# Four-stage transformer: landmark, local and causal attention, then mixture of experts

A Trainium2 kernel in Tile, and a series of changes to it. Each change is traced through the code, then its result is given.

`Net` keeps the input tokens `x` in SBUF as `NT` blocks of 128 tokens, two blocks for each of `B` batches, and the stages `landmark`, `local`, `causal` and `experts` work on them in turn. TensorE does the projections, scores, transposes and products into PSUM; ScalarE does exponentials and copies, VectorE reductions and normalisation, and GpSimd masks and SBUF elementwise work. PSUM is handed out as two-bank tiles by `psum2` (tag `big`, two slots) and one-bank tiles by `psum1` (tag `one`, four slots), eight banks in all. In `landmark`, a first loop over the batches collects column sums of the landmark kernel in `cs` to get one scale `inv_c`; then each batch runs six steps of an iterative inverse in `iterate` and is closed by `finish`. Tile derives every semaphore from the tile accesses, and a tile's slot is handed on only after its last reader.

## The inputs

The reference program's inputs, by name, type and shape:

~~~text
L0_attn_x: float32 [16, 256, 128]
L0_attn_Wq: float32 [128, 128]
L0_attn_bq: float32 [128]
L0_attn_Wk: float32 [128, 128]
L0_attn_bk: float32 [128]
L0_attn_Wv: float32 [128, 128]
L0_attn_bv: float32 [128]
L0_ffn_wqkv: float32 [2, 128, 1536]
L0_ffn_q_scale: float32 [2, 64]
L0_ffn_k_scale: float32 [2, 64]
L0_ffn_wo: float32 [2, 512, 128]
L0_ffn_ln_g: float32 [2, 128]
L0_ffn_ln_b: float32 [2, 128]
L0_ffn_w1: float32 [2, 128, 682]
L0_ffn_b1: float32 [2, 682]
L0_ffn_w2: float32 [2, 341, 128]
L0_ffn_b2: float32 [2, 128]
L1_attn_W_kqv: float32 [128, 384]
L1_attn_m: float32 [16, 1, 1]
L1_ffn_Wg: float32 [8, 128]
L1_ffn_bg: float32 [8]
L1_ffn_W1: float32 [8, 64, 128]
L1_ffn_W2: float32 [8, 128, 64]
~~~

## The kernel

This version passes the check below. Parts that the changes do not touch are left out, as marked.

~~~python
import math
from contextlib import ExitStack
import concourse.bass as bass
import concourse.tile as tile
from concourse import bass_isa, mybir
from concourse._compat import with_exitstack
from concourse.masks import make_identity
FP = mybir.dt.float32
U32 = mybir.dt.uint32
I32 = mybir.dt.int32
AF = mybir.ActivationFunctionType
ALU = mybir.AluOpType
AX = mybir.AxisListType
P = 128
NEG = -1e30
LOWEST = -3e38
STAGES = ("landmark", "local", "causal", "experts")
def bc(ap, shape):
    return ap.to_broadcast(shape)
class Net:
    def __init__(self, tc, ctx, x, out):
        self.tc, self.nc, self.out = tc, tc.nc, out
        nc = self.nc
        self.NT = x.shape[0] * x.shape[1] // P
        self.B = x.shape[0]
        self.turn = 0
        self.const = ctx.enter_context(tc.tile_pool(name="const", bufs=1))
        self.small = ctx.enter_context(tc.tile_pool(name="small", bufs=4))
        self.big = ctx.enter_context(tc.tile_pool(name="big", bufs=2, space=bass.MemoryType.PSUM))
        self.one = ctx.enter_context(tc.tile_pool(name="one", bufs=4, space=bass.MemoryType.PSUM))
        self.x = self.const.tile([P, self.NT, P], FP, name="x")
        xt = x.flatten_outer_dims().rearrange("(t p) c -> p t c", p=P)
        for b in range(self.B):
            eng = nc.sync if b % 2 == 0 else nc.scalar
            eng.dma_start(out=self.x[:, 2 * b : 2 * b + 2, :], in_=xt[:, 2 * b : 2 * b + 2, :])
        self.ident = self.const.tile([P, P], FP, name="ident")
        make_identity(nc, self.ident)
        self.eps = self.const.tile([P, 1], FP, name="eps")
        nc.gpsimd.memset(self.eps, 1e-5)
    def psum2(self):
        return self.big.tile([P, 2, 512], FP, tag="big", name="ps2")
    def psum1(self):
        return self.one.tile([P, 512], FP, tag="one", name="ps1")
    def evac(self, out, in_):
        self.turn += 1
        if self.turn % 2:
            self.nc.scalar.copy(out, in_)
        else:
            self.nc.vector.tensor_copy(out, in_)
    def transpose(self, out, in_):
        n = in_.shape[0]
        self.nc.tensor.transpose(out, in_, self.ident[:n, :n])
    def load(self, pool, name, ap, shape, eng=None):
        t = pool.tile(shape, FP, name=name)
        (eng or self.nc.sync).dma_start(out=t, in_=ap)
        return t
    def load_rows(self, pool, name, ap, n):
        t = pool.tile([P, n], FP, name=name)
        self.nc.gpsimd.dma_start(out=t, in_=ap.partition_broadcast(P))
        return t
    def stats(self, mv, parts):
        nc = self.nc
        st = self.small.tile([P, len(parts), 6], FP, tag="bnst", name="bnst")
        for i, part in enumerate(parts):
            nc.vector.bn_stats(st[:, i, :], part)
        nc.vector.bn_aggr(mv, st.rearrange("p a b -> p (a b)"))
    def rstd(self, pool, mv, name):
        nc = self.nc
        r = pool.tile([P, self.NT], FP, name=name)
        nc.scalar.activation(r, mv[:, :, 1], AF.Sqrt, bias=self.eps)
        nc.vector.reciprocal(r, r)
        return r
    def ln(self, pool, name):
        mv = pool.tile([P, self.NT, 2], FP, name=f"mv_{name}")
        for t in range(self.NT):
            self.stats(mv[:, t, :], [self.x[:, t, :]])
        return mv, self.rstd(pool, mv, f"rs_{name}")
    def normal(self, out, in_, mv, rs, t):
        self.nc.vector.tensor_scalar(
            out, in_, mv[:, t, 0:1], rs[:, t : t + 1], ALU.subtract, ALU.mult
        )
    def ln_transposed(self, pool, work, name):
        mv, rs = self.ln(pool, name)
        hT = pool.tile([P, self.NT * P], FP, name=f"hT_{name}")
        for t0 in range(0, self.NT, 4):
            n = min(4, self.NT - t0)
            ps = self.psum1()
            for k in range(n):
                h = work.tile([P, P], FP, tag="lnh", name="lnh")
                self.normal(h, self.x[:, t0 + k, :], mv, rs, t0 + k)
                self.transpose(ps[:, k * P : (k + 1) * P], h)
            self.evac(hT[:, t0 * P : (t0 + n) * P], ps[:, : n * P])
        return hT
    def add_ln(self, pool, o, name, last=False):
        nc = self.nc
        mv = pool.tile([P, self.NT, 2], FP, name=f"omv_{name}")
        for t in range(self.NT):
            self.stats(mv[:, t, :], [o[:, t, :]])
# ... lines 99 to 106 left out
    def heads_t(self, pool, tag, w, rhs, n, scale, bias, bufs):
        nc = self.nc
        ps = self.psum2() if n > P else self.psum1()
        flat = ps.rearrange("p a b -> p (a b)") if n > P else ps
        for g in range(4):
# ... lines 112 to 114 left out
        t = pool.tile([P, 4, n], FP, tag=tag, name=tag, bufs=bufs)
# ... lines 116 to 118 left out
        else:
            nc.vector.scalar_tensor_tensor(
                t, got, scale, bc(bias.unsqueeze(2), [P, 4, n]), ALU.mult, ALU.add
            )
        return t
    def values(self, pool, hT, w, b, bias, bufs):
        nc = self.nc
        ps = self.psum1()
        va = pool.tile([P, 2, 16, 9], FP, tag="va", name="va", bufs=bufs)
        nc.gpsimd.memset(va[:, :, :, 8:9], 1.0)
        for t in range(2):
# ... lines 130 to 137 left out
            if bias is None:
                nc.scalar.copy(va[:, t, :, 0:8], got)
            else:
                nc.vector.tensor_tensor(
                    va[:, t, :, 0:8], got, bias.rearrange("p (h d) -> p h d", d=8), ALU.add
                )
        return va
    def landmark(self, wq, bq, wk, bk, wv, bv):
        nc, tc, NT, B = self.nc, self.tc, self.NT, self.B
        SC = 1.0 / math.sqrt(math.sqrt(8.0))
        with ExitStack() as ctx:
            keep = ctx.enter_context(tc.tile_pool(name="lm_keep", bufs=1))
            work = ctx.enter_context(tc.tile_pool(name="lm_work", bufs=2))
            wqs = self.load(keep, "wqs", wq, [P, 4, P])
            wks = self.load(keep, "wks", wk, [P, 4, P], nc.scalar)
            wvs = self.load(keep, "wvs", wv, [P, P])
            bqs = self.load(keep, "bqs", bq, [P, 4])
            bks = self.load(keep, "bks", bk, [P, 4])
            bvs = self.load_rows(keep, "bvs", bv, P)
            nc.vector.tensor_scalar(bqs, bqs, SC, None, ALU.mult)
            nc.vector.tensor_scalar(bks, bks, SC, None, ALU.mult)
            eyes = {}
            for v in (7.0, 15.0, 3.25):
                eyes[v] = keep.tile([P, P], FP, name=f"eye{int(v)}")
                nc.gpsimd.tensor_scalar(eyes[v], self.ident, v, None, ALU.mult)
            hT = self.ln_transposed(keep, work, "lm")
            hlT = keep.tile([P, NT * 64], FP, name="hlT")
            pairs = hT.rearrange("c (m s) -> c m s", s=2)
# ... lines 166 to 168 left out
            o = keep.tile([P, NT, P], FP, name="lm_o")
            def landmarks(b):
                rhs = hlT[:, b * P : (b + 1) * P]
                ql = self.heads_t(work, "ql", wqs, rhs, P, 0.5 * SC, bqs, 2)
                kl = self.heads_t(work, "kl", wks, rhs, P, 0.5 * SC, bks, 2)
                return ql, kl
            def head(i):
                return 4 * (i % 4) + i // 4
            def score(ps, lhs, rhs, r, g0, n, m0=0):
                width = rhs.shape[2]
                for g in range(g0, g0 + n):
                    for jj in range(2):
                        p0 = 32 * (2 * r + jj)
                        nc.tensor.matmul(
                            ps[:, jj, (g - g0) * width : (g - g0 + 1) * width],
                            lhsT=lhs[p0 : p0 + 8, g, m0 : m0 + P],
                            rhs=rhs[p0 : p0 + 8, g, :],
                            start=True,
                            stop=True,
                        )
            def exponentials(tag, ps, n, width, sums=None):
                nm = self.small.tile([P, 2 * n], FP, tag=f"nm{n}", name="nm")
                flat = ps.rearrange("p j c -> p (j c)").rearrange("p (i c) -> p i c", c=width)
                nc.vector.tensor_reduce(nm, flat, AX.X, ALU.max, negate=True)
                e = work.tile([P, 2 * n, width], FP, tag=tag, name=tag)
                for i in range(2 * n):
                    nc.scalar.activation(
                        e[:, i, :],
                        flat[:, i, :],
                        AF.Exp,
                        bias=nm[:, i : i + 1],
                        accum_out=None if sums is None else sums[:, i : i + 1],
                    )
                return e
            def kernel_2(ql, kl, r):
                ps = self.psum2()
                score(ps, ql, kl, r, 0, 4)
                sums = self.small.tile([P, 8], FP, tag="sums", name="sums")
                e = exponentials("e2", ps, 4, P, sums)
                nc.vector.reciprocal(sums, sums)
                return e, sums
            cs = self.psum1()
            for b in range(B):
                ql, kl = landmarks(b)
                for r in range(2):
                    e, inv = kernel_2(ql, kl, r)
                    for i in range(8):
                        at = b * 16 + r * 8 + i
                        nc.tensor.matmul(
                            cs[:, at : at + 1],
                            lhsT=e[:, i, :],
                            rhs=inv[:, i : i + 1],
                            start=True,
                            stop=True,
                        )
            cm = keep.tile([P, 1], FP, name="cm")
            nc.vector.tensor_reduce(cm, cs[:, : B * 16], AX.X, ALU.max)
            inv_c = keep.tile([P, 1], FP, name="inv_c")
            nc.gpsimd.partition_all_reduce(inv_c, cm, P, bass_isa.ReduceOp.max)
            nc.vector.reciprocal(inv_c, inv_c)
            def front(b):
# ... lines 230 to 235 left out
                for r in range(2):
                    e, inv = kernel_2(ql, kl, r)
                    k = work.tile([P, 8, P], FP, tag="k2", name="k2", bufs=4)
                    nc.gpsimd.tensor_tensor(
                        k, e, bc(inv.unsqueeze(2), [P, 8, P]), ALU.mult
                    )
                    pt = self.psum2()
                    ptf = pt.rearrange("p j c -> p (j c)")
                    for i in range(8):
                        self.transpose(ptf[:, i * P : (i + 1) * P], k[:, i, :])
                    kt = work.tile([P, 8, P], FP, tag="k2t", name="k2t")
                    nc.scalar.copy(kt.rearrange("p i m -> p (i m)"), ptf)
                    k2.append(k)
                    k2t.append(kt)
                yps = self.psum1()
                yv = yps[:, :144].rearrange("p (i d) -> p i d", d=9)
                for r in range(2):
                    for gh in range(2):
                        ps = self.psum2()
                        score(ps, ql, kp, r, 2 * gh, 2)
                        e = exponentials("e3", ps, 2, 256)
                        pt = self.psum2()
                        ptf = pt.rearrange("p j c -> p (j c)")
                        for i in range(4):
# ... lines 260 to 262 left out
                        et = work.tile([P, 8, P], FP, tag="e3t", name="e3t")
# ... lines 264 to 274 left out
                yinv = self.small.tile([P, 16], FP, tag="yinv", name="yinv")
                nc.vector.reciprocal(yinv, yv[:, :, 8])
                y = work.tile([P, 16, 8], FP, tag="y", name="y", bufs=3)
                nc.vector.tensor_tensor(
                    y, yv[:, :, 0:8], bc(yinv.unsqueeze(2), [P, 16, 8]), ALU.mult
                )
                return qp, kl, k2, k2t, y
            def kernel_1(qp, kl):
                e1t = {}
                for t in range(2):
                    for r in range(2):
                        ps = self.psum2()
                        score(ps, qp, kl, r, 0, 4, t * P)
                        e = exponentials("e1", ps, 4, P)
                        pt = self.psum2()
                        ptf = pt.rearrange("p j c -> p (j c)")
                        for i in range(8):
                            self.transpose(ptf[:, i * P : (i + 1) * P], e[:, i, :])
                        et = work.tile([P, 8, P], FP, tag="e1t", name="e1t", bufs=4)
                        self.evac(et.rearrange("p i m -> p (i m)"), ptf)
                        e1t[t, r] = et
                return e1t
            def iterate(k2t, y):
                A = []
                for q in range(4):
                    ps = self.psum1()
                    for k in range(4):
                        kt = k2t[q // 2][:, 4 * (q % 2) + k, :]
                        nc.tensor.matmul(
                            ps[:, k * P : (k + 1) * P], lhsT=kt, rhs=kt, start=True, stop=True
                        )
                    a = work.tile([P, 4, P], FP, tag="A", name="A", bufs=6)
                    nc.scalar.activation(
                        a.rearrange("p k m -> p (k m)"), ps, AF.Copy, scale=inv_c
                    )
                    A.append(a)
                def product(lhs, rhs):
                    ps = self.psum1()
                    for k in range(4):
                        nc.tensor.matmul(
                            ps[:, k * P : (k + 1) * P],
                            lhsT=lhs[:, k, :],
                            rhs=rhs[:, k, :],
                            start=True,
                            stop=True,
                        )
                    return ps.rearrange("p (k m) -> p k m", k=4)
                def eye(v):
                    return bc(eyes[v].unsqueeze(1), [P, 4, P])
                for it in range(6):
                    t2, C = [], []
                    for q in range(4):
                        t1 = work.tile([P, 4, P], FP, tag="t1", name="t1", bufs=4)
                        nc.gpsimd.tensor_tensor(t1, eye(7.0), A[q], ALU.subtract)
                        got = product(A[q], t1)
                        t = work.tile([P, 4, P], FP, tag="t2", name="t2", bufs=4)
# ... lines 331 to 334 left out
                    for q in range(4):
                        got = product(A[q], t2[q])
                        c = work.tile([P, 4, P], FP, tag="C", name="C", bufs=5)
                        nc.vector.scalar_tensor_tensor(
                            c, got, -0.25, eye(3.25), ALU.mult, ALU.add
                        )
                        C.append(c)
                    if it < 5:
                        for q in range(4):
                            got = product(A[q], C[q])
                            A[q] = work.tile([P, 4, P], FP, tag="A", name="A", bufs=6)
                            nc.scalar.copy(A[q], got)
                    ps = self.psum1()
                    for i in range(16):
                        nc.tensor.matmul(
                            ps[:, i * 8 : (i + 1) * 8],
                            lhsT=C[i // 4][:, i % 4, :],
                            rhs=y[:, i, :],
                            start=True,
                            stop=True,
                        )
                    y = work.tile([P, 16, 8], FP, tag="y", name="y", bufs=3)
                    nc.scalar.copy(y.rearrange("p i d -> p (i d)"), ps[:, :P])
                return y
            def finish(b, k2, y, e1t):
                ps = self.psum1()
                for i in range(16):
                    nc.tensor.matmul(
                        ps[:, i * 8 : (i + 1) * 8],
                        lhsT=k2[i // 8][:, i % 8, :],
                        rhs=y[:, i, :],
                        start=True,
                        stop=True,
                    )
                u = work.tile([P, 16, 9], FP, tag="u", name="u")
                nc.gpsimd.memset(u[:, :, 8:9], 1.0)
                nc.vector.tensor_scalar(
                    u[:, :, 0:8],
                    ps[:, :P].rearrange("p (i d) -> p i d", d=8),
                    inv_c,
                    None,
                    ALU.mult,
                )
                for t in range(2):
                    ps = self.psum1()
                    for i in range(16):
                        at = head(i) * 9
                        nc.tensor.matmul(
                            ps[:, at : at + 9],
                            lhsT=e1t[t, i // 8][:, i % 8, :],
                            rhs=u[:, i, :],
                            start=True,
                            stop=True,
                        )
                    self.heads_out(o[:, 2 * b + t, :], ps)
            qp, kl, k2, k2t, y = front(0)
            for b in range(B):
# ... lines 392 to 395 left out
                if ahead:
                    qp, kl, k2, k2t, y = ahead
            self.add_ln(keep, o, "lm")
    def heads_out(self, o, ps):
        nc = self.nc
        v = ps[:, :144].rearrange("p (h d) -> p h d", d=9)
        inv = self.small.tile([P, 16], FP, tag="oinv", name="oinv")
        nc.vector.reciprocal(inv, v[:, :, 8])
        nc.vector.tensor_tensor(
            o.rearrange("p (h d) -> p h d", d=8),
            v[:, :, 0:8],
            bc(inv.unsqueeze(2), [P, 16, 8]),
            ALU.mult,
        )
    def local(self, wqkv, qs, ks, wo, lg, lb, w1, b1, w2, b2, rot):
        nc, tc, NT, B = self.nc, self.tc, self.NT, self.B
        HID = w2.shape[1]
        CH = [(c, min(P, HID - c)) for c in range(0, HID, P)]
        with ExitStack() as ctx:
            keep = ctx.enter_context(tc.tile_pool(name="lo_keep", bufs=1))
            W = []
            rots = self.load(keep, "rots", rot.rearrange("a (t p) d -> p a t d", p=P), [P, 4, 2, 64])
            ones = keep.tile([1, P], FP, name="ones")
            nc.gpsimd.memset(ones, 1.0)
            for l in range(2):
                w = {}
                w["qkv"] = self.load(keep, f"wqkv{l}", wqkv[l], [P, 1536])
                w["wo"] = self.load(
                    keep, f"wo{l}", wo[l].rearrange("(k p) c -> p k c", p=P), [P, 4, P], nc.scalar
                )
                w["w1"] = self.load(keep, f"w1{l}", w1[l], [P, 2 * HID], nc.scalar)
                w["w2"] = keep.tile([P, len(CH), P], FP, name=f"w2{l}")
                w["b1"] = keep.tile([P, 2, len(CH)], FP, name=f"b1{l}")
# ... lines 429 to 438 left out
                for s, (name, sc, mul) in enumerate((("q", qs, 8.0), ("k", ks, 1.0))):
                    row = self.load_rows(keep, f"{name}s{l}", sc[l], 64)
                    t = keep.tile([P, 2, 2, 64], FP, name=f"rot{name}{l}")
# ... lines 442 to 454 left out
            for n, shift in ((128, 0), (192, 64)):
                m = keep.tile([P, n], FP, name=f"mask{n}")
# ... lines 457 to 466 left out
            z = keep.tile([P, NT, P], FP, name="z")
            mv, rs = self.ln(keep, "lo")
            for t in range(NT):
                self.normal(z[:, t, :], self.x[:, t, :], mv, rs, t)
            for l in range(2):
                self.local_attention(z, W[l], masks)
                self.local_ffn(z, W[l], CH, ones, HID)
            self.add_ln(keep, z, "lo")
    def local_attention(self, z, w, masks):
        nc, tc, B = self.nc, self.tc, self.B
        G = 2
        with ExitStack() as ctx:
            proj = ctx.enter_context(tc.tile_pool(name="la_proj", bufs=2 * G))
            work = ctx.enter_context(tc.tile_pool(name="la_work", bufs=2))
            def project(b, ss, bb):
                ps = self.psum1()
                for t in range(2):
                    self.transpose(ps[:, t * P : (t + 1) * P], z[:, 2 * b + t, :])
                sh = work.tile([P, 257], FP, tag="sh", name="sh")
# ... lines 486 to 488 left out
                qk = proj.tile([P, 2, 2, 8, 64], FP, tag="qk", name="qk")
                va = proj.tile([P, 2, 8, 65], FP, tag="lva", name="lva")
                vp = proj.tile([64, 8, 65], FP, tag="lvp", name="lvp")
                nc.gpsimd.memset(va[:, :, :, 64:65], 1.0)
                nc.gpsimd.memset(vp[:, :, 64:65], 1.0)
                for t in range(2):
                    cols = sh[:, t * P : (t + 1) * P]
                    for s, name in enumerate("qk"):
                        ps = self.psum1()
                        nc.tensor.matmul(
                            ps, lhsT=cols, rhs=w["qkv"][:, s * 512 : (s + 1) * 512],
# ... lines 500 to 503 left out
                        sq = work.tile([P, 8, 64], FP, tag="sq", name="sq")
                        nc.scalar.activation(sq, v, AF.Square)
                        nc.vector.tensor_reduce(ss[:, bb, t, s, :], sq, AX.X, ALU.add)
                        t1 = work.tile([P, 8, 64], FP, tag="rt1", name="rt1")
# ... lines 508 to 510 left out
                        t2 = work.tile([P, 8, 64], FP, tag="rt2", name="rt2")
# ... lines 512 to 518 left out
                        nc.gpsimd.tensor_tensor(qk[:, t, s, :, :], t1, t2, ALU.add)
                    ps = self.psum1()
                    nc.tensor.matmul(
                        ps, lhsT=cols, rhs=w["qkv"][:, 1024:1536], start=True, stop=True
                    )
                    nc.scalar.copy(va[:, t, :, 0:64], ps.rearrange("p (h d) -> p h d", d=64))
                ps = self.psum1()
                nc.tensor.matmul(
                    ps[0:64, :], lhsT=sh[:, 64:128], rhs=w["qkv"][:, 1024:1536],
                    start=True, stop=True,
                )
                nc.scalar.copy(vp[:, :, 0:64], ps[0:64, :].rearrange("p (h d) -> p h d", d=64))
                return qk, va, vp
            def prepare(b0):
                n = min(G, B - b0)
                ss = self.small.tile([P, n, 2, 2, 8], FP, tag="ss", name="ss")
                got = [project(b0 + bb, ss, bb) for bb in range(n)]
# ... lines 536 to 539 left out
                for bb, (qk, _, _) in enumerate(got):
                    for t in range(2):
# ... lines 542 to 545 left out
                        )
                return got
            def attend(b, qk, va, vp):
                kT = work.tile([P, 4, 256], FP, tag="kT", name="kT")
                qT = work.tile([P, 4, 256], FP, tag="qT", name="qT")
                for t in range(2):
                    for s, to in enumerate((qT, kT)):
                        ps = self.psum1()
                        v = qk[:, t, s].rearrange("p h d -> p (h d)")
                        for hp in range(4):
# ... lines 556 to 561 left out
                for t in range(2):
                    nk, k0 = (128, 0) if t == 0 else (192, 64)
                    per = 4 if t == 0 else 2
                    sm = work.tile([P, 8, nk], FP, tag=f"sm{t}", name="sm")
                    mx = self.small.tile([P, 8], FP, tag="lmx", name="lmx")
                    for hp0 in range(0, 4, per):
                        ps = self.psum2()
                        for hp in range(hp0, hp0 + per):
                            at = (hp - hp0) * nk
# ... lines 571 to 591 left out
                    nm = self.small.tile([P, 8], FP, tag="lnm", name="lnm")
# ... lines 593 to 598 left out
                    if t == 1:
                        ps = self.psum2()
                        flat = ps.rearrange("p j c -> p (j c)")
                        for h in range(8):
                            self.transpose(flat[0:64, h * P : (h + 1) * P], sm[:, h, 0:64])
                        pp = work.tile([64, 8, P], FP, tag="pp", name="pp")
                        self.evac(pp.rearrange("p h n -> p (h n)"), flat[0:64, :])
                        parts.append((pp, vp))
                    ps = self.psum2()
                    flat = ps.rearrange("p j c -> p (j c)")
                    for h in range(8):
                        self.transpose(flat[:, h * P : (h + 1) * P], sm[:, h, nk - P :])
                    pc = work.tile([P, 8, P], FP, tag="pc", name="pc")
                    self.evac(pc.rearrange("p h n -> p (h n)"), flat)
                    parts.append((pc, va[:, t]))
                    ps = self.psum2()
                    for h in range(8):
                        at = (h % 4) * 65
# ... lines 617 to 624 left out
                    inv = self.small.tile([P, 8], FP, tag="linv", name="linv")
                    ov = ps[:, :, :260].rearrange("p j (h d) -> p j h d", d=65)
                    nc.vector.reciprocal(inv.rearrange("p (j h) -> p j h", j=2), ov[:, :, :, 64])
                    ob = work.tile([P, 8, 64], FP, tag="ob", name="ob")
                    for j in range(2):
# ... lines 630 to 634 left out
                        )
                    ps = self.psum1()
                    flat = ob.rearrange("p h d -> p (h d)")
                    for k in range(4):
                        self.transpose(ps[:, k * P : (k + 1) * P], flat[:, k * P : (k + 1) * P])
                    oT = work.tile([P, 4, P], FP, tag="oT", name="oT")
                    self.evac(oT.rearrange("p k n -> p (k n)"), ps)
                    ps = self.psum1()
                    for k in range(4):
                        nc.tensor.matmul(
# ... lines 645 to 656 left out
    def local_ffn(self, z, w, CH, ones, HID):
        nc, tc, NT = self.nc, self.tc, self.NT
        with ExitStack() as ctx:
            keep = ctx.enter_context(tc.tile_pool(name="lf_keep", bufs=1))
            work = ctx.enter_context(tc.tile_pool(name="lf_work", bufs=2))
            zs = keep.tile([P, NT, 64], FP, name="zs")
            mv = keep.tile([P, NT, 2], FP, name="fmv")
# ... lines 664 to 670 left out
            for t0 in range(0, NT, 4):
                nt = min(4, NT - t0)
                n = nt * P
                ps = self.psum1()
                for k in range(nt):
                    h = work.tile([P, P], FP, tag="fh", name="fh")
                    self.normal(h[:, 0:64], z[:, t0 + k, 0:64], mv, rs, t0 + k)
                    self.normal(h[:, 64:P], zs[:, t0 + k, :], mv, rs, t0 + k)
                    self.transpose(ps[:, k * P : (k + 1) * P], h)
                hT = work.tile([P, 512], FP, tag="fhT", name="fhT")
                nc.vector.tensor_scalar(hT[:, :n], ps[:, :n], w["lg"], w["lb"], ALU.mult, ALU.add)
                u = work.tile([P, len(CH), 512], FP, tag="fu", name="fu")
                for k, (c, m) in enumerate(CH):
                    pg = self.psum1()
                    nc.tensor.matmul(
                        pg[:m, :n], lhsT=w["w1"][:, HID + c : HID + c + m], rhs=hT[:, :n],
                        start=True, stop=True,
                    )
                    pa = self.psum1()
                    nc.tensor.matmul(
                        pa[:m, :n], lhsT=w["w1"][:, c : c + m], rhs=hT[:, :n],
                        start=True, stop=True,
                    )
                    g = work.tile([P, 512], FP, tag="fg", name="fg")
# ... lines 695 to 700 left out
                    )
                ps = self.psum1()
                for i in range(nt):
                    to = ps[:, i * P : (i + 1) * P]
                    nc.tensor.matmul(to, lhsT=ones, rhs=w["b2"], start=True, stop=False)
                    for k, (c, m) in enumerate(CH):
                        nc.tensor.matmul(
                            to, lhsT=u[:m, k, i * P : (i + 1) * P], rhs=w["w2"][:m, k, :],
                            start=False, stop=(k == len(CH) - 1),
                        )
                zz = z[:, t0 : t0 + nt, :].rearrange("p t c -> p (t c)")
                nc.vector.tensor_tensor(zz, ps[:, :n], zz, ALU.add)
    def causal(self, wk, wq, wv, m):
        nc, tc, NT, B = self.nc, self.tc, self.NT, self.B
        SC = 1.0 / math.sqrt(128.0)
        with ExitStack() as ctx:
            keep = ctx.enter_context(tc.tile_pool(name="ca_keep", bufs=1))
            work = ctx.enter_context(tc.tile_pool(name="ca_work", bufs=2))
            wks = self.load(keep, "cwk", wk, [P, 4, P])
            wqs = self.load(keep, "cwq", wq, [P, 4, P], nc.scalar)
            wvs = self.load(keep, "cwv", wv, [P, P])
            ms = self.load_rows(keep, "ms", m, 16)
            rel_i = keep.tile([P, 256], I32, name="rel_i")
            nc.gpsimd.iota(rel_i, pattern=[[1, 256]], base=-128, channel_multiplier=-1)
            rel = keep.tile([P, 256], FP, name="rel")
            nc.vector.tensor_copy(rel, rel_i)
            mask = keep.tile([P, 256], FP, name="cmask")
            nc.gpsimd.memset(mask, 0.0)
# ... lines 729 to 732 left out
            bm = keep.tile([P, 16, 256], FP, name="bm")
            for h in range(16):
                nc.vector.scalar_tensor_tensor(
                    bm[:, h, :], rel, ms[:, h : h + 1], mask, ALU.mult, ALU.add
                )
            hT = self.ln_transposed(keep, work, "ca")
            o = keep.tile([P, NT, P], FP, name="ca_o")
            for b in range(B):
# ... lines 741 to 744 left out
                for t in range(2):
                    nk = P * (t + 1)
                    n = 4 // (t + 1)
                    xps = self.psum1()
                    for r in range(2):
                        for g0 in range(0, 4, n):
                            ps = self.psum2()
                            s = work.tile([P, 2 * n, nk], FP, tag="cs", name="cs")
                            mx = self.small.tile([P, 2 * n], FP, tag=f"cmx{t}", name="cmx")
# ... lines 754 to 774 left out
                            nm = self.small.tile([P, 2 * n], FP, tag=f"cnm{t}", name="cnm")
                            nc.vector.tensor_scalar(nm, mx, -1.0, None, ALU.mult)
                            for i in range(2 * n):
                                nc.scalar.activation(
                                    s[:, i, :], s[:, i, :], AF.Exp, bias=nm[:, i : i + 1]
                                )
                            pt = self.psum2()
                            flat = pt.rearrange("p j c -> p (j c)")
                            sf = s.rearrange("p i c -> p (i c)")
# ... lines 784 to 787 left out
                            et = work.tile([P, 8, P], FP, tag="cet", name="cet")
# ... lines 789 to 793 left out
                                        xps[:, h * 9 : (h + 1) * 9],
                                        lhsT=et[:, i * (t + 1) + c, :],
                                        rhs=va[:, c, h, :],
                                        start=(c == 0),
                                        stop=(c == t),
                                    )
                    self.heads_out(o[:, 2 * b + t, :], xps)
            self.add_ln(keep, o, "ca")
    def experts(self, wg, bg, w1, w2):
        nc, tc, NT = self.nc, self.tc, self.NT
        with ExitStack() as ctx:
            keep = ctx.enter_context(tc.tile_pool(name="ex_keep", bufs=1))
            work = ctx.enter_context(tc.tile_pool(name="ex_work", bufs=2))
            wgs = self.load(keep, "wgs", wg, [P, 8])
            w1s = self.load(keep, "w1s", w1, [P, 512], nc.scalar)
            w2s = self.load(keep, "w2s", w2.rearrange("(k p) d -> p k d", p=P), [P, 4, P])
            bgs = self.load_rows(keep, "bgs", bg, 8)
            sel = keep.tile([8, 4, P], FP, name="sel")
            nc.gpsimd.memset(sel, 1.0)
            nc.gpsimd.affine_select(
                out=sel, in_=sel, compare_op=ALU.is_ge, fill=0.0,
                base=0, pattern=[[P, 4], [1, P]], channel_multiplier=-64,
            )
# ... lines 817 to 820 left out
            num_i = keep.tile([P, 8], I32, name="num_i")
            nc.gpsimd.iota(num_i, pattern=[[1, 8]], base=0, channel_multiplier=0)
            num = keep.tile([P, 8], FP, name="num")
            nc.vector.tensor_copy(num, num_i)
            hT = self.ln_transposed(keep, work, "ex")
            ps = self.psum1()
            for t in range(NT):
                nc.tensor.matmul(
# ... lines 829 to 831 left out
            lg = keep.tile([P, NT, 8], FP, name="lg")
# ... lines 833 to 838 left out
            top = keep.tile([P, NT, 8], FP, name="top")
            idx = keep.tile([P, NT, 8], U32, name="idx")
# ... lines 841 to 843 left out
            idf = keep.tile([P, NT, 2], FP, name="idf")
            nc.vector.tensor_copy(idf, idx[:, :, 0:2])
            g2 = keep.tile([P, NT], FP, name="g2")
            nc.vector.tensor_tensor(g2, top[:, :, 1], top[:, :, 0], ALU.subtract)
            nc.scalar.activation(g2, g2, AF.Exp)
            g1 = keep.tile([P, NT], FP, name="g1")
# ... lines 850 to 853 left out
            gate = keep.tile([P, NT, 8], FP, name="gate")
            for k, g in enumerate((g1, g2)):
                hot = keep.tile([P, NT, 8], FP, name=f"hot{k}")
# ... lines 857 to 866 left out
            o = keep.tile([P, NT, P], FP, name="ex_o")
            for t0 in range(0, NT, 4):
                nt = min(4, NT - t0)
                n = nt * P
                ps = self.psum1()
                for k in range(nt):
                    self.transpose(ps[0:8, k * P : (k + 1) * P], gate[:, t0 + k, :])
                gT = work.tile([8, 512], FP, tag="gT", name="gT")
                self.nc.vector.tensor_copy(gT[:, :n], ps[0:8, :n])
                u = work.tile([P, 4, 512], FP, tag="eu", name="eu")
                for k in range(4):
                    ph = self.psum1()
                    nc.tensor.matmul(
                        ph[:, :n], lhsT=w1s[:, k * P : (k + 1) * P],
                        rhs=hT[:, t0 * P : t0 * P + n], start=True, stop=True,
                    )
                    pg = self.psum1()
                    nc.tensor.matmul(
                        pg[:, :n], lhsT=sel[:, k, :], rhs=gT[:, :n], start=True, stop=True
                    )
                    g = work.tile([P, 512], FP, tag="eg", name="eg")
                    nc.scalar.activation(g[:, :n], ph[:, :n], AF.Gelu)
                    nc.vector.tensor_tensor(u[:, k, :n], pg[:, :n], g[:, :n], ALU.mult)
                ps = self.psum1()
                for i in range(nt):
                    for k in range(4):
# ... lines 893 to 898 left out
                        )
                self.evac(o[:, t0 : t0 + nt, :].rearrange("p t c -> p (t c)"), ps[:, :n])
            self.add_ln(keep, o, "ex", last=True)
@with_exitstack
def kernel_body(ctx: ExitStack, tc: tile.TileContext, a: dict, out: bass.AP):
    net = Net(tc, ctx, a["x"], out)
    if "landmark" in STAGES:
        net.landmark(a["wq"], a["bq"], a["wk"], a["bk"], a["wv"], a["bv"])
# ... lines 907 to 918 left out
def _padded(w):
    import numpy as np
    w = np.asarray(w)
    if w.ndim == 1:
        to = np.zeros((4, 32, 4), w.dtype)
        to[:, :8, :] = w.reshape(4, 4, 8).transpose(1, 2, 0)
        return to.reshape(128, 4)
    to = np.zeros((128, 4, 4, 32), w.dtype)
    to[..., :8] = w.reshape(128, 4, 4, 8)
    return to.reshape(128, 4, 128)
def _rotation():
    import numpy as np
# ... lines 931 to 939 left out
    sc = np.concatenate([scale, scale], 1)
    return np.stack([c * sc, s * sc, c / sc, s / sc]).astype(f)
def _arrays(i):
    import numpy as np
# ... lines 944 to 972 left out
    }
    return {k: np.ascontiguousarray(v) for k, v in out.items()}
def kernel(**inputs):
    import concourse.bacc as _bacc
# ... lines 977 to 981 left out
    for name, a in given.items():
        arrays[f"in_{name}_dram"] = a
        args[name] = nc.dram_tensor(
            f"in_{name}_dram", a.shape, mybir.dt.from_np(a.dtype), kind="ExternalInput"
        ).ap()
    out = nc.dram_tensor("out_0_dram", given["x"].shape, FP, kind="ExternalOutput").ap()
    with _tile.TileContext(nc) as tc:
        kernel_body(tc, args, out)
    r = _run(nc, [arrays], core_ids=[0])
    return r.results[0]["out_0_dram"]
~~~

## The check

Each version is built for the chip and then run in the instruction-level simulator with its race detector on. The run must end, and the outputs must be finite and agree with the reference within bounds. A version can fail by a data race (a PSUM bank conflict among them), a semaphore race, a deadlock, NaN or inf, wrong values, a read of memory that it has not written, or a refusal by the build. The simulator fills memory that was never written with NaN and refuses most reads of bytes that still belong to an earlier tile. Tile gives a tile its slot at its first write; tiles of one tag take their slots in the order in which the code first writes them, while other ready work may be reordered; a deadlock over slots is found when the kernel is built.

## Change 1, to the kernel above

~~~diff
--- before.py
+++ after.py
@@ -26,8 +26,6 @@
         self.turn = 0
         self.const = ctx.enter_context(tc.tile_pool(name="const", bufs=1))
         self.small = ctx.enter_context(tc.tile_pool(name="small", bufs=4))
-        self.big = ctx.enter_context(tc.tile_pool(name="big", bufs=2, space=bass.MemoryType.PSUM))
-        self.one = ctx.enter_context(tc.tile_pool(name="one", bufs=4, space=bass.MemoryType.PSUM))
         self.x = self.const.tile([P, self.NT, P], FP, name="x")
         xt = x.flatten_outer_dims().rearrange("(t p) c -> p t c", p=P)
         for b in range(self.B):
@@ -37,6 +35,10 @@
         make_identity(nc, self.ident)
         self.eps = self.const.tile([P, 1], FP, name="eps")
         nc.gpsimd.memset(self.eps, 1e-5)
+    def psum(self, ctx, big, one, name):
+        tc, space = self.tc, bass.MemoryType.PSUM
+        self.big = ctx.enter_context(tc.tile_pool(name=f"big_{name}", bufs=big, space=space))
+        self.one = ctx.enter_context(tc.tile_pool(name=f"one_{name}", bufs=one, space=space))
     def psum2(self):
         return self.big.tile([P, 2, 512], FP, tag="big", name="ps2")
     def psum1(self):
@@ -146,6 +148,10 @@
         nc, tc, NT, B = self.nc, self.tc, self.NT, self.B
         SC = 1.0 / math.sqrt(math.sqrt(8.0))
         with ExitStack() as ctx:
+            self.psum(ctx, 2, 1, "lm")
+            chain = ctx.enter_context(
+                tc.tile_pool(name="lm_chain", bufs=3, space=bass.MemoryType.PSUM)
+            )
             keep = ctx.enter_context(tc.tile_pool(name="lm_keep", bufs=1))
             work = ctx.enter_context(tc.tile_pool(name="lm_work", bufs=2))
             wqs = self.load(keep, "wqs", wq, [P, 4, P])
@@ -294,10 +300,12 @@
                         self.evac(et.rearrange("p i m -> p (i m)"), ptf)
                         e1t[t, r] = et
                 return e1t
+            def psum_chain():
+                return chain.tile([P, 512], FP, tag="chain", name="psc")
             def iterate(k2t, y):
                 A = []
                 for q in range(4):
-                    ps = self.psum1()
+                    ps = psum_chain()
                     for k in range(4):
                         kt = k2t[q // 2][:, 4 * (q % 2) + k, :]
                         nc.tensor.matmul(
@@ -309,7 +317,7 @@
                     )
                     A.append(a)
                 def product(lhs, rhs):
-                    ps = self.psum1()
+                    ps = psum_chain()
                     for k in range(4):
                         nc.tensor.matmul(
                             ps[:, k * P : (k + 1) * P],
@@ -344,7 +352,7 @@
                             got = product(A[q], C[q])
                             A[q] = work.tile([P, 4, P], FP, tag="A", name="A", bufs=6)
                             nc.scalar.copy(A[q], got)
-                    ps = self.psum1()
+                    ps = psum_chain()
                     for i in range(16):
                         nc.tensor.matmul(
                             ps[:, i * 8 : (i + 1) * 8],
@@ -357,7 +365,7 @@
                     nc.scalar.copy(y.rearrange("p i d -> p (i d)"), ps[:, :P])
                 return y
             def finish(b, k2, y, e1t):
-                ps = self.psum1()
+                ps = psum_chain()
                 for i in range(16):
                     nc.tensor.matmul(
                         ps[:, i * 8 : (i + 1) * 8],
@@ -376,7 +384,7 @@
                     ALU.mult,
                 )
                 for t in range(2):
-                    ps = self.psum1()
+                    ps = psum_chain()
                     for i in range(16):
                         at = head(i) * 9
                         nc.tensor.matmul(
@@ -412,6 +420,7 @@
         HID = w2.shape[1]
         CH = [(c, min(P, HID - c)) for c in range(0, HID, P)]
         with ExitStack() as ctx:
+            self.psum(ctx, 2, 4, "lo")
             keep = ctx.enter_context(tc.tile_pool(name="lo_keep", bufs=1))
             W = []
             rots = self.load(keep, "rots", rot.rearrange("a (t p) d -> p a t d", p=P), [P, 4, 2, 64])
@@ -714,6 +723,7 @@
         nc, tc, NT, B = self.nc, self.tc, self.NT, self.B
         SC = 1.0 / math.sqrt(128.0)
         with ExitStack() as ctx:
+            self.psum(ctx, 2, 4, "ca")
             keep = ctx.enter_context(tc.tile_pool(name="ca_keep", bufs=1))
             work = ctx.enter_context(tc.tile_pool(name="ca_work", bufs=2))
             wks = self.load(keep, "cwk", wk, [P, 4, P])
@@ -802,6 +812,7 @@
     def experts(self, wg, bg, w1, w2):
         nc, tc, NT = self.nc, self.tc, self.NT
         with ExitStack() as ctx:
+            self.psum(ctx, 2, 4, "ex")
             keep = ctx.enter_context(tc.tile_pool(name="ex_keep", bufs=1))
             work = ctx.enter_context(tc.tile_pool(name="ex_work", bufs=2))
             wgs = self.load(keep, "wgs", wg, [P, 8])
~~~

The change moves the PSUM pools from the constructor into each stage and gives `landmark` a three-slot `chain` pool for tiles in `iterate` and `finish`. Two things are to be checked: whether the pools open in each stage fit the eight PSUM banks, and whether `landmarks(b)` can always get a `one_lm` slot between the first write of `cs` and its last read.

A `psum2` tile is `[P, 2, 512]` FP, two banks of 2 KiB; `psum1` and `chain` tiles are one bank. In `landmark` the pools take 2 × 2 + 1 + 3 = 8 banks. Each `self.psum(ctx, 2, 4, ...)` takes 4 + 4 = 8, inside that stage's own `ExitStack`. The banks fit.

`landmarks(b)` calls `heads_t` with `n` equal to `P`, so `ps = self.psum2() if n > P else self.psum1()` draws from `one_lm`, which has one slot. At b = 0 both tiles come before the first matmul into `cs`. From that matmul `cs` owns the slot until `nc.vector.tensor_reduce(cm, cs[:, : B * 16], AX.X, ALU.max)`, after the loop.

At b = 1 the `ql` projection needs a slot: one exists, none is free. The reduce waits for the matmuls into columns 16 and up. Those need `e` from `kernel_2(ql, kl, r)`, which needs `ql` of b = 1, whose PSUM tile needs the slot of `cs`. First-write order keeps that tile behind `cs`, so the circle cannot open and the build deadlocks.

Verdict: it deadlocks.

Result: the version deadlocked.

~~~text
DeadlockException: Deadlock detected!
Tile va_3678 (needed by I-3679, InstMemset from kernel.py::130) is waiting for a slot of tag 'va' (without tag= or offset=, a tile's tag is its name) of pool 'lm_work' (bufs=2); all of that tag's slots are held by va_1570, va_2594.
Tile u_4984 (needed by I-4985, InstMemset from kernel.py::378) is waiting for a slot of tag 'u' (without tag= or offset=, a tile's tag is its name) of pool 'lm_work' (bufs=2); all of that tag's slots are held by u_2816, u_3900.
Tile ps1_426 (needed by I-427, InstMatmult from kernel.py::114) is waiting for a slot of tag 'one' of pool 'one_lm' (bufs=1); all of that tag's slots are held by ps1_351.
If the tiles on a line above must be live at the same time, raise bufs= for their tag or give some of them another tag.
  line 999, in kernel: with _tile.TileContext(nc) as tc:
~~~

## Change 2, to the kernel above

~~~diff
--- before.py
+++ after.py
@@ -26,8 +26,6 @@
         self.turn = 0
         self.const = ctx.enter_context(tc.tile_pool(name="const", bufs=1))
         self.small = ctx.enter_context(tc.tile_pool(name="small", bufs=4))
-        self.big = ctx.enter_context(tc.tile_pool(name="big", bufs=2, space=bass.MemoryType.PSUM))
-        self.one = ctx.enter_context(tc.tile_pool(name="one", bufs=4, space=bass.MemoryType.PSUM))
         self.x = self.const.tile([P, self.NT, P], FP, name="x")
         xt = x.flatten_outer_dims().rearrange("(t p) c -> p t c", p=P)
         for b in range(self.B):
@@ -37,6 +35,10 @@
         make_identity(nc, self.ident)
         self.eps = self.const.tile([P, 1], FP, name="eps")
         nc.gpsimd.memset(self.eps, 1e-5)
+    def psum(self, ctx, big, one, name):
+        tc, space = self.tc, bass.MemoryType.PSUM
+        self.big = ctx.enter_context(tc.tile_pool(name=f"big_{name}", bufs=big, space=space))
+        self.one = ctx.enter_context(tc.tile_pool(name=f"one_{name}", bufs=one, space=space))
     def psum2(self):
         return self.big.tile([P, 2, 512], FP, tag="big", name="ps2")
     def psum1(self):
@@ -82,9 +84,9 @@
     def ln_transposed(self, pool, work, name):
         mv, rs = self.ln(pool, name)
         hT = pool.tile([P, self.NT * P], FP, name=f"hT_{name}")
-        for t0 in range(0, self.NT, 4):
-            n = min(4, self.NT - t0)
-            ps = self.psum1()
+        for t0 in range(0, self.NT, 8):
+            n = min(8, self.NT - t0)
+            ps = self.psum2().rearrange("p a b -> p (a b)")
             for k in range(n):
                 h = work.tile([P, P], FP, tag="lnh", name="lnh")
                 self.normal(h, self.x[:, t0 + k, :], mv, rs, t0 + k)
@@ -146,6 +148,10 @@
         nc, tc, NT, B = self.nc, self.tc, self.NT, self.B
         SC = 1.0 / math.sqrt(math.sqrt(8.0))
         with ExitStack() as ctx:
+            self.psum(ctx, 2, 1, "lm")
+            chain = ctx.enter_context(
+                tc.tile_pool(name="lm_chain", bufs=3, space=bass.MemoryType.PSUM)
+            )
             keep = ctx.enter_context(tc.tile_pool(name="lm_keep", bufs=1))
             work = ctx.enter_context(tc.tile_pool(name="lm_work", bufs=2))
             wqs = self.load(keep, "wqs", wq, [P, 4, P])
@@ -207,7 +213,9 @@
                 e = exponentials("e2", ps, 4, P, sums)
                 nc.vector.reciprocal(sums, sums)
                 return e, sums
-            cs = self.psum1()
+            def psum_chain():
+                return chain.tile([P, 512], FP, tag="chain", name="psc")
+            cs = psum_chain()
             for b in range(B):
                 ql, kl = landmarks(b)
                 for r in range(2):
@@ -297,7 +305,7 @@
             def iterate(k2t, y):
                 A = []
                 for q in range(4):
-                    ps = self.psum1()
+                    ps = psum_chain()
                     for k in range(4):
                         kt = k2t[q // 2][:, 4 * (q % 2) + k, :]
                         nc.tensor.matmul(
@@ -309,7 +317,7 @@
                     )
                     A.append(a)
                 def product(lhs, rhs):
-                    ps = self.psum1()
+                    ps = psum_chain()
                     for k in range(4):
                         nc.tensor.matmul(
                             ps[:, k * P : (k + 1) * P],
@@ -357,7 +365,7 @@
                     nc.scalar.copy(y.rearrange("p i d -> p (i d)"), ps[:, :P])
                 return y
             def finish(b, k2, y, e1t):
-                ps = self.psum1()
+                ps = psum_chain()
                 for i in range(16):
                     nc.tensor.matmul(
                         ps[:, i * 8 : (i + 1) * 8],
@@ -376,7 +384,7 @@
                     ALU.mult,
                 )
                 for t in range(2):
-                    ps = self.psum1()
+                    ps = psum_chain()
                     for i in range(16):
                         at = head(i) * 9
                         nc.tensor.matmul(
@@ -412,6 +420,7 @@
         HID = w2.shape[1]
         CH = [(c, min(P, HID - c)) for c in range(0, HID, P)]
         with ExitStack() as ctx:
+            self.psum(ctx, 2, 4, "lo")
             keep = ctx.enter_context(tc.tile_pool(name="lo_keep", bufs=1))
             W = []
             rots = self.load(keep, "rots", rot.rearrange("a (t p) d -> p a t d", p=P), [P, 4, 2, 64])
@@ -714,6 +723,7 @@
         nc, tc, NT, B = self.nc, self.tc, self.NT, self.B
         SC = 1.0 / math.sqrt(128.0)
         with ExitStack() as ctx:
+            self.psum(ctx, 2, 4, "ca")
             keep = ctx.enter_context(tc.tile_pool(name="ca_keep", bufs=1))
             work = ctx.enter_context(tc.tile_pool(name="ca_work", bufs=2))
             wks = self.load(keep, "cwk", wk, [P, 4, P])
@@ -802,6 +812,7 @@
     def experts(self, wg, bg, w1, w2):
         nc, tc, NT = self.nc, self.tc, self.NT
         with ExitStack() as ctx:
+            self.psum(ctx, 2, 4, "ex")
             keep = ctx.enter_context(tc.tile_pool(name="ex_keep", bufs=1))
             work = ctx.enter_context(tc.tile_pool(name="ex_work", bufs=2))
             wgs = self.load(keep, "wgs", wg, [P, 8])
~~~

The change opens PSUM pools per stage, moves `cs` and most of the `iterate` and `finish` tiles to a `chain` pool, and has `ln_transposed` use two-bank tiles. Two things are to be checked: whether every tile request in `landmark` can be met while `cs` holds a `chain` slot, and whether each transpose in `ln_transposed` writes within one bank of its eight-block tile.

`cs` takes one of three `chain` slots. Until its reduce into `cm`, the loop draws PSUM only from `one_lm` (`heads_t` with `n` equal to `P`) and `big_lm` (`kernel_2`), never from `chain`. In `iterate` and `finish` each `chain` tile is consumed before the next is drawn: by the `AF.Copy` activation, by the use of `got`, by `u`, by `heads_out`. The single `one_lm` slot serves `heads_t`, `values`, `yps` and the `y` tile, which are likewise drawn one after another. First writes on a tag follow code order, so each request waits only on readers earlier in the code, and no circle forms.

In `ln_transposed` the flattened tile has 1024 floats, and block `k` fills bytes 512k to 512k + 512. Blocks 0 to 3 end exactly at 2048, the bank boundary; blocks 4 to 7 fill the second bank, so no transpose straddles. `evac` then reads up to two banks in one instruction, which the Trainium skill permits under "Advanced Engine Details and Errata". The same `t0` and `n` index `hT`.

Verdict: it passes the check.

Result: the version passed the check.

## Change 3, on top of change 2

~~~diff
--- before.py
+++ after.py
@@ -84,9 +84,9 @@
     def ln_transposed(self, pool, work, name):
         mv, rs = self.ln(pool, name)
         hT = pool.tile([P, self.NT * P], FP, name=f"hT_{name}")
-        for t0 in range(0, self.NT, 8):
-            n = min(8, self.NT - t0)
-            ps = self.psum2().rearrange("p a b -> p (a b)")
+        for t0 in range(0, self.NT, 4):
+            n = min(4, self.NT - t0)
+            ps = self.psum1()
             for k in range(n):
                 h = work.tile([P, P], FP, tag="lnh", name="lnh")
                 self.normal(h, self.x[:, t0 + k, :], mv, rs, t0 + k)
@@ -302,6 +302,8 @@
                         self.evac(et.rearrange("p i m -> p (i m)"), ptf)
                         e1t[t, r] = et
                 return e1t
+            def psum_chain():
+                return chain.tile([P, 512], FP, tag="chain", name="psc")
             def iterate(k2t, y):
                 A = []
                 for q in range(4):
@@ -352,7 +354,7 @@
                             got = product(A[q], C[q])
                             A[q] = work.tile([P, 4, P], FP, tag="A", name="A", bufs=6)
                             nc.scalar.copy(A[q], got)
-                    ps = self.psum1()
+                    ps = psum_chain()
                     for i in range(16):
                         nc.tensor.matmul(
                             ps[:, i * 8 : (i + 1) * 8],
~~~

The change returns `ln_transposed` to four-block `psum1` tiles, defines `psum_chain` a second time, and takes the tile for the new `y` from `chain`. Two things are to be checked: whether the three `chain` slots serve the products and the `y` tile of `iterate` without a circular wait, and whether `cs` and `iterate` each find a bound `psum_chain` when they run.

In one pass of `iterate` with `it < 5` the `chain` draws are 4 + 4 + 4 products and one tile for `y`; the last pass draws 4 + 4 + 1. A product's `ps` is consumed through `got`, which is rebound at the next product, and the `y` tile is read by `nc.scalar.copy(y.rearrange("p i d -> p (i d)"), ps[:, :P])` directly after its 16 matmuls. Those matmuls read `C` and `y` in SBUF and need no second PSUM tile. In code order one of three slots is live at a time, and first writes on the tag keep that order, so no wait closes on itself. The four-block tile in `ln_transposed` is 512 floats, one bank, and `evac` reads it before the next draw from the single `one_lm` slot.

The first `def psum_chain():` stands directly before `cs = psum_chain()`, so `cs` finds it. The second rebinds the same name in `landmark` before `front(0)`, ahead of any call of `iterate`. Both bodies draw from pool `chain` with tag `chain`, hence the same three slots.

Verdict: it passes the check.

Result: the version passed the check.

## Change 4, on top of change 2

~~~diff
--- before.py
+++ after.py
@@ -26,6 +26,8 @@
         self.turn = 0
         self.const = ctx.enter_context(tc.tile_pool(name="const", bufs=1))
         self.small = ctx.enter_context(tc.tile_pool(name="small", bufs=4))
+        self.big = ctx.enter_context(tc.tile_pool(name="big", bufs=2, space=bass.MemoryType.PSUM))
+        self.one = ctx.enter_context(tc.tile_pool(name="one", bufs=4, space=bass.MemoryType.PSUM))
         self.x = self.const.tile([P, self.NT, P], FP, name="x")
         xt = x.flatten_outer_dims().rearrange("(t p) c -> p t c", p=P)
         for b in range(self.B):
@@ -352,7 +354,7 @@
                             got = product(A[q], C[q])
                             A[q] = work.tile([P, 4, P], FP, tag="A", name="A", bufs=6)
                             nc.scalar.copy(A[q], got)
-                    ps = self.psum1()
+                    ps = psum_chain()
                     for i in range(16):
                         nc.tensor.matmul(
                             ps[:, i * 8 : (i + 1) * 8],
~~~

The change opens pools `big` and `one` in the constructor again, beside the pools of each stage, and takes the tile for the new `y` from `chain`. Two things are to be checked: whether the constructor's pools leave each stage's pools the PSUM banks they need, and whether the `y` tile and the products of `iterate` can share three `chain` slots without a circular wait.

The only draws from `self.big` and `self.one` are the `tile` calls in `psum2` and `psum1`, which read the attribute when called. The constructor calls neither. Each stage runs `self.psum(...)` as the first statement inside its `with ExitStack() as ctx:`, which rebinds both attributes before the stage's first draw. Slots belong to a tag and are sized by the tiles drawn with it, and a tile gets its slot at its first write. The constructor's pools receive no tile, so they have no tag and occupy zero banks. The stages keep 2 × 2 + 1 + 3 = 8 or 2 × 2 + 4 = 8 banks.

In `iterate` the sixteen matmuls into the `y` tile read `C` and the old `y`, both in SBUF, and `nc.scalar.copy` empties the tile before the next product is drawn. A product is consumed through `got` before that name is rebound. One `chain` slot is live at a time in code order, of three, and `cs` has been reduced before `front(0)`. Each request therefore waits only on earlier code.

Verdict: it passes the check.

Result: the version passed the check.

## Change 5, on top of change 2

~~~diff
--- before.py
+++ after.py
@@ -213,9 +213,7 @@
                 e = exponentials("e2", ps, 4, P, sums)
                 nc.vector.reciprocal(sums, sums)
                 return e, sums
-            def psum_chain():
-                return chain.tile([P, 512], FP, tag="chain", name="psc")
-            cs = psum_chain()
+            cs = self.psum1()
             for b in range(B):
                 ql, kl = landmarks(b)
                 for r in range(2):
@@ -302,6 +300,8 @@
                         self.evac(et.rearrange("p i m -> p (i m)"), ptf)
                         e1t[t, r] = et
                 return e1t
+            def psum_chain():
+                return chain.tile([P, 512], FP, tag="chain", name="psc")
             def iterate(k2t, y):
                 A = []
                 for q in range(4):
@@ -352,7 +352,7 @@
                             got = product(A[q], C[q])
                             A[q] = work.tile([P, 4, P], FP, tag="A", name="A", bufs=6)
                             nc.scalar.copy(A[q], got)
-                    ps = self.psum1()
+                    ps = psum_chain()
                     for i in range(16):
                         nc.tensor.matmul(
                             ps[:, i * 8 : (i + 1) * 8],
~~~

The change takes `cs` from `psum1`, moves the definition of `psum_chain` down to just before `iterate`, and takes the tile for the new `y` from `chain`. Two things are to be checked: whether the single `one_lm` slot can serve both `cs` and the tiles of `heads_t` requested while `cs` is live, and whether `psum_chain` is bound before `iterate` and `finish` call it.

`heads_t` picks its tile by `ps = self.psum2() if n > P else self.psum1()`, and `landmarks(b)` passes `P` for `n`, so both of its projections use tag `one`. Pool `one_lm` was opened with one slot. In code order the tag's first writes are the `ql` and `kl` projections of b = 0, then `cs`, then the `ql` projection of b = 1. The first two are emptied into SBUF and hand the slot on. `cs` then holds it until the reduce into `cm`, which reads `cs[:, : B * 16]` after the whole loop.

For b = 1 the `ql` projection waits on that slot, with one taken and none free. `cs` is released after the reduce; the reduce waits for the b = 1 matmuls into `cs`; those read `e` from `kernel_2(ql, kl, r)`; and `ql` waits for the projection. The circle is closed, whatever other work is moved forward.

`psum_chain` is defined in the body of `landmark` before `front(0)` and the batch loop, so its name is bound for `iterate` and `finish`. The slot wait alone deadlocks the build.

Verdict: it deadlocks.

Result: the version deadlocked.

~~~text
DeadlockException: Deadlock detected!
Tile va_3670 (needed by I-3671, InstMemset from kernel.py::130) is waiting for a slot of tag 'va' (without tag= or offset=, a tile's tag is its name) of pool 'lm_work' (bufs=2); all of that tag's slots are held by va_1562, va_2586.
Tile u_4976 (needed by I-4977, InstMemset from kernel.py::378) is waiting for a slot of tag 'u' (without tag= or offset=, a tile's tag is its name) of pool 'lm_work' (bufs=2); all of that tag's slots are held by u_2808, u_3892.
Tile ps1_418 (needed by I-419, InstMatmult from kernel.py::114) is waiting for a slot of tag 'one' of pool 'one_lm' (bufs=1); all of that tag's slots are held by ps1_343.
If the tiles on a line above must be live at the same time, raise bufs= for their tag or give some of them another tag.
  line 999, in kernel: with _tile.TileContext(nc) as tc:
~~~

## Change 6, on top of change 3

~~~diff
--- before.py
+++ after.py
@@ -26,6 +26,8 @@
         self.turn = 0
         self.const = ctx.enter_context(tc.tile_pool(name="const", bufs=1))
         self.small = ctx.enter_context(tc.tile_pool(name="small", bufs=4))
+        self.big = ctx.enter_context(tc.tile_pool(name="big", bufs=2, space=bass.MemoryType.PSUM))
+        self.one = ctx.enter_context(tc.tile_pool(name="one", bufs=4, space=bass.MemoryType.PSUM))
         self.x = self.const.tile([P, self.NT, P], FP, name="x")
         xt = x.flatten_outer_dims().rearrange("(t p) c -> p t c", p=P)
         for b in range(self.B):
@@ -213,9 +215,7 @@
                 e = exponentials("e2", ps, 4, P, sums)
                 nc.vector.reciprocal(sums, sums)
                 return e, sums
-            def psum_chain():
-                return chain.tile([P, 512], FP, tag="chain", name="psc")
-            cs = psum_chain()
+            cs = self.psum1()
             for b in range(B):
                 ql, kl = landmarks(b)
                 for r in range(2):
@@ -307,7 +307,7 @@
             def iterate(k2t, y):
                 A = []
                 for q in range(4):
-                    ps = psum_chain()
+                    ps = self.psum1()
                     for k in range(4):
                         kt = k2t[q // 2][:, 4 * (q % 2) + k, :]
                         nc.tensor.matmul(
@@ -319,7 +319,7 @@
                     )
                     A.append(a)
                 def product(lhs, rhs):
-                    ps = psum_chain()
+                    ps = self.psum1()
                     for k in range(4):
                         nc.tensor.matmul(
                             ps[:, k * P : (k + 1) * P],
@@ -386,7 +386,7 @@
                     ALU.mult,
                 )
                 for t in range(2):
-                    ps = psum_chain()
+                    ps = self.psum1()
                     for i in range(16):
                         at = head(i) * 9
                         nc.tensor.matmul(
~~~

The change opens `big` and `one` in the constructor again and takes `cs`, the products and first tiles of `iterate`, and the output tiles of `finish` from `psum1`. Two things are to be checked: whether the constructor's pools leave the stage pools their PSUM banks, and whether the `one_lm` slot is available to `landmarks(b)` for every batch while `cs` is live.

The constructor's `big` and `one` are replaced on `self` by `self.psum(...)` at the head of every stage, and `__init__` draws no tile from them. Slots come into being with a tag's tiles, so these two pools take no bank, and `landmark` keeps 4 + 1 + 3 = 8. The first place holds.

`cs = self.psum1()` now draws from `one_lm`, opened with one slot by `self.psum(ctx, 2, 1, "lm")`. `landmarks(b)` projects `ql` and `kl` through `heads_t` with `n` equal to `P`, which also selects `psum1`. The tiles of `ln_transposed` and the projections of b = 0 pass through the slot first. The first matmul into `cs[:, at : at + 1]` then takes it, and the last reader of `cs` is the `tensor_reduce` into `cm` behind the loop.

At b = 1 the `ql` projection finds zero free slots. The slot needs the reduce, the reduce needs the columns from `at` = 16, these need `kernel_2` of b = 1, and that needs `ql`. Nothing in the circle can move. The tiles of `iterate` and `finish` on this tag lie behind it, so the deadlock is met in this first batch loop.

Verdict: it deadlocks.

Result: the version deadlocked.

~~~text
DeadlockException: Deadlock detected!
Tile va_3684 (needed by I-3685, InstMemset from kernel.py::132) is waiting for a slot of tag 'va' (without tag= or offset=, a tile's tag is its name) of pool 'lm_work' (bufs=2); all of that tag's slots are held by va_1576, va_2600.
Tile u_4990 (needed by I-4991, InstMemset from kernel.py::380) is waiting for a slot of tag 'u' (without tag= or offset=, a tile's tag is its name) of pool 'lm_work' (bufs=2); all of that tag's slots are held by u_2822, u_3906.
Tile ps1_432 (needed by I-433, InstMatmult from kernel.py::116) is waiting for a slot of tag 'one' of pool 'one_lm' (bufs=1); all of that tag's slots are held by ps1_357.
If the tiles on a line above must be live at the same time, raise bufs= for their tag or give some of them another tag.
  line 1001, in kernel: with _tile.TileContext(nc) as tc:
~~~
